# A change to a kernel

A Trainium2 kernel in raw Bass. Each change is traced through the code before it is run; then its result is given, and at the end why.

## The inputs

The reference program's inputs, by name, type and shape:

~~~text
x: float32 [32, 64, 1024]
itok_B_0_15: int32 [32]
condB_coeff: float32 [32]
mask_Bx4096x4096_ik1: int32 [32, 1024, 1024]
L0_cond_weights: float32 [16, 64, 64]
L0_cond2_W: float32 [1024, 1024]
L0_cond2_b: float32 [1024]
L0_ffn_w_int: int8 [1024, 1024]
L0_ffn_w_scale: float32 []
L0_ffn_bias: float32 [1024]
~~~

## The kernel

This version passes the check below. Parts that the changes do not touch are left out, as marked.

~~~python
from contextlib import ExitStack
import numpy as np
import concourse.bass as bass
from concourse import mybir
F32 = mybir.dt.float32
F32R = mybir.dt.float32r
BF16 = mybir.dt.bfloat16
I32 = mybir.dt.int32
I8 = mybir.dt.int8
U32 = mybir.dt.uint32
ALU = mybir.AluOpType
ACT = mybir.ActivationFunctionType
AX = mybir.AxisListType
P = 128
B, C, L = 32, 64, 1024
PAIRS = B * C // P
LAST = PAIRS - 1
HALF = L // 2
KC = L // P
QT = L // 4
TAU = QT + 2
TOPK = 6
NCOND = 16
MAGIC = 12582912.0
STEPS = 2 * KC
CHUNKS = PAIRS * STEPS
R = 10
LEAD = 2
ODD_STORED = tuple(range(3, LAST, 2))
LATE_STORED = (0, 1)
LATE_TOP = LAST - 3
LATE_AT = {(9, 0): 1, (11, 0): 0}
ON_CHIP = (2, 4, 6, 8, 10, 12, 14)
STORED = tuple(sorted(ODD_STORED + LATE_STORED))
FWD_AT, EYE_AT, B2_AT, INV_AT = 0, QT, QT + P // 2, QT + P // 2 + KC
TABLE = INV_AT + TAU
ROW = L + B + 1
GAP = 104.0
KEEP = 0.8
HALVES = tuple((k, i) for k in range(KC) for i in range(2))
FIRST_LINEAR = (0, 1, 1, 1, 2, 1, 2, 2, 1, 2, 2, 1, 0, 0, 0, 0)
OWN_LINEAR = (1, 2, 1, 2, 1, 2, 1, 1, 1, 0, 0, 0, 0, 0, 0, 0)
AHEAD_LINEAR = (0, 0, 0, 0, 0, 0, 0, 0, 0, 0, 0, 0, 0, 1, 1, 2)
DVE_STEPS = (1, 3, 4, 6, 12, 13)
DVE_FIRST = (1, 3, 5, 8, 12, 13)
SIGNS_AHEAD = 4
POOL_WEIGHTS = 2
def bf16_words(a):
    bits = np.ascontiguousarray(a, dtype=np.float32).view(np.uint32)
    half = ((bits + 0x7FFF + ((bits >> 16) & 1)) >> 16).astype(np.uint16)
    return np.ascontiguousarray(half).view(np.int32)
def screen_tables():
    t = np.arange(QT) + 0.5
    k = 2 * np.arange(QT) + 1
    w = 2 * np.pi / L
    fwd = np.cos(w * np.outer(t, k)).reshape(2, P, QT).transpose(1, 0, 2).reshape(P, 2 * QT)
    inv = np.zeros((P, 2, TAU))
    inv[:, :, :QT + 1] = (2 / L * np.cos(w * np.outer(k, np.arange(QT + 1)))).reshape(2, P, QT + 1).transpose(1, 0, 2)
    return bf16_words(fwd), bf16_words(inv.reshape(P, 2 * TAU)), np.eye(P, dtype=np.float32)
def wait(eng, sem, value):
    if value > 0:
        eng.wait_ge(sem, value)
def by_dve(t):
    if t >= CHUNKS - 2:
        return t == CHUNKS - 1
    if t == 1:
        return True
    return (t - LEAD) % STEPS in (DVE_STEPS if t >= STEPS + LEAD else DVE_FIRST)
def dve_signs(t):
    return sum(by_dve(u) for u in range(t + 1))
def act_signs(t):
    return sum(not by_dve(u) for u in range(t + 1))
def linear_halves(p, s):
    own = FIRST_LINEAR if p == 0 else OWN_LINEAR
    first = sum(own[:s]) + (sum(AHEAD_LINEAR) if p > 0 else 0)
    halves = [(p, first + j) for j in range(own[s])]
    if p < LAST:
        halves += [(p + 1, sum(AHEAD_LINEAR[:s]) + j) for j in range(AHEAD_LINEAR[s])]
    return halves
LAST_PARTS = (slice(0, HALF), slice(HALF, HALF + QT), slice(HALF + QT, L))
def rows_of(b):
    return slice(C * b, C * b + C)
def adaln_attn_ffn(nc, x_in, itok, mask, cond_w, w2t, wqt, consts, tables, t_eye, out):
    x_rows = x_in.rearrange("(n a) c t -> n (a c) t", a=2)
    out_rows = out.rearrange("(n a) c t -> n (a c) t", a=2)
    mask_units = mask.rearrange("b (u p k) o -> (b u) p k o", k=2, p=P)
    x1_dram = nc.dram_tensor("x1_scratch", (PAIRS, P, L), F32, kind="Internal").ap()
    with ExitStack() as ctx:
        place = {}
        def sb(name, shape, dt):
            place[name] = -(-nc.sbuf_base // 32) * 32
            return ctx.enter_context(nc.sbuf_tensor(name, shape, dt))
        def over(earlier, name, shape, dt, skip=0):
            return nc.alloc_sbuf_tensor_at(name, shape, dt, offset=place[earlier] + skip)
        def ps(name, shape):
            return ctx.enter_context(nc.psum_tensor(name, shape, F32))
        def sem(name):
            return ctx.enter_context(nc.semaphore(name))
        w_hi, w_lo = sb("w_hi", [P, KC, L], F32R), sb("w_lo", [P, KC, L], F32R)
        w_raw = over("w_lo", "w_raw", [P, KC, L], F32)
        h2t = sb("h2t", [P, PAIRS, KC, P], F32)
        ring = sb("ring", [P, R, L], F32R)
        ring_i = over("ring", "ring_i", [P, R, L], I32)
        xs = [sb(f"xs{q}", [P, KC, 4, C], F32R) for q in range(2)]
        xw = sb("xw", [P, KC, P], F32R)
        x_odd = sb("x_odd", [P, L], F32)
        x_keep = [sb(f"x_keep{i}", [P, L], F32) for i in range(len(ON_CHIP))]
        y = over("h2t", "y", [P, L], F32, LAST * 4 * L)
        front = (LAST - 1) * 4 * L
        bias_row = over("h2t", "bias_row", [P, L], F32, (LAST - 2) * 4 * L)
        eye = sb("eye", [P, P], F32)
        cond = [sb(f"cond{q}", [P, P], F32) for q in range(2)]
        const = sb("const", [P, B + 1], F32)
        tok = sb("tok", [1, B], I32)
        table = over("h2t", "table", [P, TABLE], I32, front)
        fwd = table[:, FWD_AT:FWD_AT + QT].bitcast(BF16).rearrange("p (c q) -> p c q", c=2)
        eye16 = table[:, EYE_AT:EYE_AT + P // 2].bitcast(BF16)
        bias2 = sb("bias2", [P, KC], F32)
        inv = table[:, INV_AT:INV_AT + TAU].bitcast(BF16).rearrange("p (c q) -> p c q", c=2)
        ones = sb("ones", [P, 1], BF16)
        fold = over("h2t", "fold", [P, QT], BF16, front + 2368)
        folded_t = over("h2t", "folded_t", [P, 2, P], BF16, front + 2880)
        power_t = over("h2t", "power_t", [P, 2, P], BF16, front + 3392)
        odd_back = over("h2t", "odd_back", [P, QT], F32, front + 2880)
        other, gap = sb("other", [P, 1], F32), sb("gap", [P, 1], F32)
        clear = sb("clear", [P, 1], BF16)
        flag = sb("flag", [1, 1], I32)
        top = sb("top", [P, 8], F32)
        neg_top = sb("neg_top", [P, 1], F32)
        expo = sb("expo", [P, 8], F32)
        exp_sum = sb("exp_sum", [P, 1], F32)
        prob = sb("prob", [P, 8], F32)
        lag = sb("lag", [P, 8], U32)
        part_sum = sb("part_sum", [P, 4], F32)
        product = over("h2t", "product", [P, QT], F32, front + 2368)
        bit_u = over("h2t", "bit_u", [P, 10, 8], U32, front + 2368)
        bit, bit_not = (over("h2t", name, [P, 10, 8], F32, front + at) for name, at in (("bit", 2688), ("bit_not", 3008)))
        spare = [over(f"xs{q}", f"spare{q}", [P, 2, L], F32) for q in range(2)]
        amax_cols = sb("amax_cols", [P, PAIRS + 2], F32)
        both_rows = sb("both_rows", [P, C], F32)
        magic = sb("magic", [P, 1], F32)
        scalars = sb("scalars", [P, 72], F32)
        amax, amax_all, zero, rest, quot, xsc, inv_scale, both32 = (
            over("scalars", name, [P, 1], F32, 32 * i) for i, name in enumerate(
                ["amax", "amax_all", "zero", "rest", "quot", "xsc", "inv_scale", "both32"]))
        both = over("scalars", "both", [P, 1], BF16, 32 * 8)
# ... lines 147 to 165 left out
        def last_part(j):
            return (ab[:, 0, :], ab[:, 1, 0:QT], dif[0][:, 0, 0:QT])[j]
        odd_front = ab[:, 1, 0:QT]
        def quarters(bank):
            return ab[:, bank, :].rearrange("p (k r) -> p k r", k=4)
        def w_bf(k):
            return w_bf_a[:, k, :] if k < KC // 2 else w_bf_b[:, k - KC // 2, :]
        def w_i8(k):
            return w_words[k // (KC // 2)][:].bitcast(I8)[:, k % (KC // 2), :]
        def x_of(pair):
            if pair in LATE_STORED:
                return x_late[LATE_STORED.index(pair)]
            return x_keep[ON_CHIP.index(pair)] if pair in ON_CHIP else x_odd
        def h2_of(pair):
            return h2t[:, pair].rearrange("p k r -> p (k r)")
        def x1_of(pair):
            return back[:, STORED.index(pair), :] if pair in STORED else x_of(pair)[:]
        tok_in, table_in, eye_in, row_in = map(sem, ["tok_in", "table_in", "eye_in", "row_in"])
        bias2_sb = sem("bias2_sb")
# ... lines 185 to 213 left out
        def high_done(k):
            return (w_hi_pool, k + 1) if k < POOL_WEIGHTS else (w_hi_act, k + 1 - POOL_WEIGHTS)
        block = ctx.enter_context(nc.Block())
        @block.sync
        def _(sp):
            def load_mask(u):
                wait(sp, sign_used, 2 * u + 2 - R)
                i = 2 * u % R
                if u == CHUNKS // 2 - 1:
                    sp.dma_start(ring_i[:, i, :], mask_units[u][:, 0, :]).then_inc(mask_in[u % (R // 2)], 16)
                    sp.dma_start(ring_i[:, i + 1, :], mask_units[u][:, 1, :]).then_inc(last_mask_in, 16)
                    return
                sp.dma_start(ring_i[:, i:i + 2, :], mask_units[u]).then_inc(mask_in[u % (R // 2)], 16)
            def load_cond(pair, b):
                v = sp.value_load(tok[0:1, 2 * pair + b:2 * pair + b + 1], min_val=0, max_val=NCOND - 1)
                if b == 0:
                    wait(sp, y_mm, pair - 1)
                sp.dma_start(cond[pair % 2][rows_of(b), rows_of(b)], cond_w[v]).then_inc(cond_in[pair % 2], 16)
            def load_w(k):
                sp.dma_start(w_raw[:, k, :], w2t[:, k, :]).then_inc(w_in[k], 16)
# ... lines 234 to 286 left out
        def _(pe):
            def keep_warm(count, dst, data):
                for _ in range(count):
                    pe.matmul(dst, data[:, 0:P], data, start=True, stop=True)
            def cond_y(m, dst=ab):
                pe.wait_ge(x_in_s[m % 2], 16 * (m // 2 + 1))
                pe.wait_ge(cond_in[m % 2], 32 * (m // 2 + 1))
                if m > 1:
                    pe.wait_ge(xt_hi_sb, 2 * m)
                    pe.wait_ge(xt_lo_sb, 2 * m)
                for i in range(2):
                    mm = pe.matmul(dst[:, i, :], cond[m % 2][:], x_of(m)[:, i * HALF:(i + 1) * HALF], start=True, stop=True)
                mm.then_inc(y_mm, 1)
            def fold_transposed(n):
                pe.wait_ge(fold_sb, n + 1)
                pe.wait_ge(y_sb, n + 1)
                for c in range(2):
                    mm = pe.matmul(quarters(0)[:, c, :], fold[:, c * P:(c + 1) * P], eye16[:], start=True, stop=True)
                mm.then_inc(dt_mm, 1)
            def spectrum(n):
                pe.wait_ge(dt_sb, n + 1)
                for j in range(2):
                    for c in range(2):
                        mm = pe.matmul(quarters(1)[:, j, :], fwd[:, c, j * P:(j + 1) * P], folded_t[:, c, :],
                                       start=(c == 0), stop=(c == 1))
                mm.then_inc(f_mm, 1)
            def odd_correlation(n):
                pe.wait_ge(sq_sb, n + 1)
                for j in range(2):
                    mm = pe.matmul(ab[:, 0, 0:TAU], power_t[:, j, :], inv[:, j, :], start=(j == 0), stop=(j == 1))
                mm.then_inc(corr_mm, 1)
            def count_clear(n):
                pe.wait_ge(clear_sb, n + 1)
                pe.matmul(ab[0:1, 0, 0:1], clear[:], ones[:], start=True, stop=True).then_inc(flag_mm, 1)
            def transpose_x1(n):
                if n > 0:
                    pe.wait_ge(x1_sb, n + 1)
                if n > 0:
                    wait(pe, ht_sb, 2 * (n - 1))
                for half in range(2):
                    if n == 0:
                        pe.wait_ge(x1_half, half + 1)
                    for c in range(4):
                        k = 4 * half + c
                        mm = pe.transpose(quarters(half)[:, c, :], x_of(n)[:, 2 * P * (k // 2) + k % 2:2 * P * (k // 2 + 1):2], eye[:])
                    mm.then_inc(xt_mm, 1)
            def transpose_h2(o, half, bank):
                pe.wait_ge(s_sb, 2 * o + 2)
                for c in range(4):
                    k = 4 * half + c
                    mm = pe.transpose(quarters(bank)[:, c, :], h2t[:, o, k, :], eye[:])
                mm.then_inc(ht_mm, 1)
            def transpose_last_h2():
                pe.wait_ge(s_sb, B - 1)
                pe.wait_ge(ht_sb, 2 * LAST)
                for half in range(2):
                    for c in range(4):
                        mm = pe.transpose(quarters(half)[:, c, :], h2t[:, LAST, 4 * half + c, :], eye[:])
                    mm.then_inc(ht_mm, 1)
            def difference(p, s):
                t = STEPS * p + s
                par, c = s // KC, s % KC
                if s == 0 or p == 0 and s == KC // 2:
                    halves = 2 if p > 0 or s > 0 else 1
                    pe.wait_ge(xt_hi_sb, 2 * p + halves)
                    pe.wait_ge(xt_lo_sb, 2 * p + halves)
                if c == 0:
                    wait(pe, s_sb, 2 * p + par - 1)
                if c == 0 and p == 0:
                    pe.wait_ge((const_sb, bias_sb)[par], 1)
                if by_dve(t):
                    pe.wait_ge(dve_sign, dve_signs(t))
                else:
                    pe.wait_ge(act_sign, act_signs(t))
                lhs = xs[p % 2][:, c, 2 * par:2 * par + 2, :].rearrange("p a r -> p (a r)")
                for i in range(2):
                    mm = pe.matmul(dif[par][:, i, :], lhs, ring[:, t % R, i * HALF:(i + 1) * HALF],
                                   start=(c == 0), stop=(c == KC - 1))
                mm.then_inc(sign_used, 1)
            def linear(p, h):
                k, i = HALVES[h]
                if h == 0:
                    wait(pe, lin_sb, p)
                if h % 8 == 0:
                    pe.wait_ge(xw_sb, 2 * p + h // 8 + 1)
                    pe.wait_ge(xt_lo_sb, 2 * p + h // 8 + 1)
                if p == 0 and i == 0:
                    pe.wait_ge(*high_done(k))
                    pe.wait_ge(w_lo_sb, k + 1)
                if h == 0 and p == 0:
                    pe.wait_ge(y_sb, 2)
                lo = xs[p % 2][:, k, 1:3, :].rearrange("p a r -> p (a r)")
                cols = slice(i * HALF, (i + 1) * HALF)
                pe.matmul(lin[:, i, :], xw[:, k, :], w_hi[:, k, cols], start=(k == 0), stop=False)
                pe.matmul(lin[:, i, :], xw[:, k, :], w_lo[:, k, cols], start=False, stop=False)
                mm = pe.matmul(lin[:, i, :], lo, w_hi[:, k, cols], start=False, stop=(k == KC - 1))
                if h == len(HALVES) - 1:
                    mm.then_inc(lin_mm, 1)
            def spread_row():
                pe.wait_ge(ones_sb, 2)
                pe.wait_ge(row_in, 16)
                pe.matmul(dif[0][:, 1, 0:B + 1], ones_row[:], row[:, L:ROW], start=True, stop=True).then_inc(row_mm, 1)
                for i in range(2):
                    mm = pe.matmul(dif[1][:, i, :], ones_row[:], row[:, i * HALF:(i + 1) * HALF], start=True, stop=True)
                mm.then_inc(row_mm, 1)
            pe.wait_ge(warm_sb, 1)
            keep_warm(10, dif[0][:, 0, :], warm[:])
            cond_y(0)
            spread_row()
            pe.wait_ge(table_in, 16)
            fold_transposed(0)
            keep_warm(3, dif[0][:, 0, :], warm[:])
            spectrum(0)
            keep_warm(3, dif[0][:, 0, :], warm[:])
            odd_correlation(0)
            keep_warm(4, dif[0][:, 0, :], warm[:])
            count_clear(0)
            cond_y(1, lin)
            keep_warm(4, dif[0][:, 0, :], warm[:])
            pe.wait_ge(eye_in, 16)
            transpose_x1(0)
            keep_warm(6, dif[0][:, 0, :], warm[:])
            for p in range(PAIRS):
                o, n, m = p - 1, p + 1, p + 2
                for s in range(STEPS):
                    difference(p, s)
                    for pair, h in linear_halves(p, s):
                        linear(pair, h)
                    if s == 2 and n < PAIRS:
                        fold_transposed(n)
                    if s == 4 and n < PAIRS:
                        spectrum(n)
                    if s == 6 and o >= 0:
                        if n < PAIRS:
                            pe.wait_ge(sq_sb, n + 1)
                        transpose_h2(o, 0, 1)
                    if s == 6 and n < PAIRS:
                        odd_correlation(n)
                    if s == 8 and n < PAIRS:
                        count_clear(n)
                    if s == 8 and o >= 0:
                        pe.wait_ge(ht_sb, 2 * o + 1)
                        transpose_h2(o, 1, 1)
                    if s == 11 and n < PAIRS:
                        transpose_x1(n)
                    if s == 14 and m < PAIRS:
                        cond_y(m)
                    if s == 12 and p == LAST:
                        transpose_last_h2()
            pe.wait_ge(lin_sb, PAIRS)
            pe.wait_ge(rows_sb, 2)
            for half in range(2):
                pe.wait_ge((last_dif_act, last_dif_dve)[half], 1)
                for k in range(4 * half, 4 * half + 4):
                    mm = pe.matmul(lin[:, half, (k % 4) * C:(k % 4 + 1) * C], last_dif[:, k * P:(k + 1) * P],
                                   both_rows[:], start=True, stop=True)
                mm.then_inc(last_t, 1)
            pe.wait_ge(wq_dve, 1)
            keep_warm(20, dif[0][:, 0, :], w_bf(0)[:, 0:HALF])
            pe.wait_ge(wq_dve, 4)
            pe.wait_ge(wq_act, 4)
            for pair in range(PAIRS):
                dst, b = prod[pair % 4], pair % 2
                if pair == 0:
                    for k in range(KC):
                        if k % 2 == 0:
                            pe.wait_ge(first_q, k // 2 + 1)
                        for i in range(2):
                            mm = pe.matmul(dst[:, i, :], q8[:, b, k, :], w_bf(k)[:, i * HALF:(i + 1) * HALF],
                                           start=(k == 0), stop=(k == KC - 1))
                    mm.then_inc(mm_done, 1)
                    continue
                pe.wait_ge(q_sb, pair)
                wait(pe, acc_sb, pair - 3)
                if pair == LAST:
                    for j, cols in enumerate(LAST_PARTS):
                        if j == 2:
                            pe.wait_ge(acc_sb, 13)
                        for k in range(KC):
                            mm = pe.matmul(last_part(j), q8[:, b, k, :], w_bf(k)[:, cols], start=(k == 0), stop=(k == KC - 1))
                        mm.then_inc(last_mm, 1)
                    continue
                for i in range(2):
                    for k in range(KC):
                        mm = pe.matmul(dst[:, i, :], q8[:, b, k, :], w_bf(k)[:, i * HALF:(i + 1) * HALF],
                                       start=(k == 0), stop=(k == KC - 1))
                mm.then_inc(mm_done, 1)
        @block.scalar
        def _(act):
            def evac_y(m, src=ab):
                act.wait_ge(y_mm, m + 1)
                wait(act, x1_sb, m)
                nc.scalar.activation(y[:].rearrange("p (n c) -> p n c", n=2), src[:], ACT.Copy).then_inc(y_sb, 1)
            def evac_folded(n):
                act.wait_ge(dt_mm, n + 1)
                wait(act, f_mm, n)
                nc.scalar.activation(folded_t[:], quarters(0)[:, 0:2, :], ACT.Copy).then_inc(dt_sb, 1)
            def squares(n):
                act.wait_ge(f_mm, n + 1)
                wait(act, corr_mm, n)
                nc.scalar.activation(power_t[:], quarters(1)[:, 0:2, :], ACT.Square).then_inc(sq_sb, 1)
            def exponentials(n):
                act.wait_ge(top_sb, n + 1)
                nc.scalar.activation(expo[:, 0:TOPK], top[:, 0:TOPK], ACT.Exp, bias=neg_top[:, 0:1],
                                     accum_out=exp_sum[:, 0:1]).then_inc(exp_sb, 1)
            def xt_high(n, half):
                act.wait_ge(xt_mm, 2 * n + half + 1)
                nc.scalar.activation(xs[n % 2][:, 4 * half:4 * half + 4, 0:4:3, :],
                                     quarters(half).rearrange("p k (a r) -> p k a r", a=2), ACT.Copy).then_inc(xt_hi_sb, 1)
            def side_by_side(n, half):
                wait(act, lin_mm, n)
                ks = slice(4 * half, 4 * half + 4)
                act.wait_ge(xt_hi_sb, 2 * n + half + 1)
                nc.scalar.activation(xw[:, ks, :].rearrange("p k (a r) -> p k a r", a=2), xs[n % 2][:, ks, 0:4:3, :],
                                     ACT.Copy).then_inc(xw_sb, 1)
            def convert(t):
                if t < CHUNKS and not by_dve(t):
                    act.wait_ge(mask_in[t // 2 % (R // 2)], 16 * (t // R + 1))
                    nc.scalar.activation(ring[:, t % R, :], ring_i[:, t % R, :], ACT.Copy, scale=2.0, bias=-1.0)\
                        .then_inc(act_sign, 1)
            def evac_linear(p):
                act.wait_ge(lin_mm, p + 1)
                if 0 <= LATE_TOP - p < len(LATE_STORED):
                    act.wait_ge(late_stored[LATE_TOP - p], 16)
                if p == LAST - 2:
                    act.wait_ge(xb_sb, LAST - 1)
                if p == LAST - 1:
                    act.wait_ge(x1_sb, PAIRS)
                if p == LAST:
                    act.wait_ge(wq_dve, KC // 2)
                nc.scalar.activation(h2_of(p).rearrange("p (n c) -> p n c", n=2), lin[:], ACT.Copy).then_inc(lin_sb, 1)
            def integer_weights(k):
                act.wait_ge(wq_in[k // (KC // 2)], 16)
                nc.scalar.activation(w_bf(k), w_i8(k), ACT.Copy).then_inc(wq_act, 1)
            def weights_high(k):
                act.wait_ge(w_in[k], 16)
                nc.scalar.activation(w_hi[:, k, :], w_raw[:, k, :], ACT.Copy).then_inc(w_hi_act, 1)
            def load_x(pair):
                if x_of(pair) is x_odd:
                    wait(act, odd_stored, 16 * sum(o < pair for o in ODD_STORED))
                act.dma_start(x_of(pair)[:], x_rows[pair]).then_inc(x_in_s[pair % 2], 16)
            def store_odd(n):
                act.wait_ge(xb_sb, n + 1)
                act.dma_start(x1_dram[n], x_of(n)[:]).then_inc(odd_stored, 16)
            def store_late(i):
                act.wait_ge(xb_sb, LATE_STORED[i] + 1)
                act.dma_start(x1_dram[LATE_STORED[i]], x_late[i][:]).then_inc(late_stored[i], 16)
            load_x(0)
            act.dma_start(table[:], tables).then_inc(table_in, 16)
            act.dma_start(row[:], consts).then_inc(row_in, 16)
            act.dma_start(eye[:], t_eye).then_inc(eye_in, 16)
            act.wait_ge(tok_in, 16)
            act.wait_ge(pool_const, 2)
            v = act.value_load(tok[0:1, 1:2], min_val=0, max_val=NCOND - 1)
            act.dma_start(cond[0][rows_of(1), rows_of(1)], cond_w[v]).then_inc(cond_in[0], 16)
            load_x(1)
            act.wait_ge(y_mm, 1)
            nc.scalar.activation(y[:, HALF:L], ab[:, 1, :], ACT.Copy).then_inc(y_half, 1)
            act.wait_ge(odd_sb, 2)
            nc.scalar.activation(y[:, 0:HALF], ab[:, 0, :], ACT.Copy).then_inc(y_sb, 1)
            evac_folded(0)
            squares(0)
            act.wait_ge(row_mm, 1)
            nc.scalar.activation(const[:], dif[0][:, 1, 0:B + 1], ACT.Copy).then_inc(const_sb, 1)
            convert(0)
            act.wait_ge(row_mm, 2)
            nc.scalar.activation(bias_row[:].rearrange("p (n c) -> p n c", n=2), dif[1][:], ACT.Copy).then_inc(bias_sb, 1)
            convert(2)
            load_x(2)
            exponentials(0)
            for half in range(2):
                xt_high(0, half)
            evac_y(1, lin)
            for half in range(2):
                side_by_side(0, half)
            for p in range(PAIRS):
                o, n, m = p - 1, p + 1, p + 2
                for s in range(STEPS):
                    if s == 3 and n < PAIRS:
                        evac_folded(n)
                    if s == 5 and n < PAIRS:
                        squares(n)
                    if s == 10 and n < PAIRS:
                        exponentials(n)
                    if s == (12 if p == 0 else 9):
                        evac_linear(p)
                    if s == 12 and n < PAIRS:
                        for half in range(2):
                            xt_high(n, half)
                            side_by_side(n, half)
                    if s == 6 and p > 0 and m < PAIRS:
                        load_x(m)
                    if s == 15 and m < PAIRS:
                        evac_y(m)
                    if s == 15 and n in ODD_STORED:
                        store_odd(n)
                    if (p, s) in LATE_AT:
                        store_late(LATE_AT[p, s])
                    if p > 0 or s + LEAD >= SIGNS_AHEAD:
                        convert(STEPS * p + s + LEAD)
                    if p == 0 and s in (2, 4, 5, 7, 8, 9):
                        weights_high({2: 2, 4: 3, 5: 4, 7: 5, 8: 6, 9: 7}[s])
            act.wait_ge(sign_used, CHUNKS)
            nc.scalar.activation(last_dif[:, 0:HALF], dif[1][:, 0, :], ACT.Copy).then_inc(last_dif_act, 1)
            for k in range(KC // 2, KC):
                integer_weights(k)
            act.wait_ge(scales, 1)
            def round_h2(pair):
                src = h2t[:, pair].rearrange("p k r -> p (k r)")
                if pair == 0:
                    for j in range(1, 4):
                        cols = slice(j * QT, (j + 1) * QT)
                        nc.scalar.activation(rnd[:, 0, cols], src[:, cols], ACT.Identity, bias=magic[:, 0:1],
                                             scale=inv_scale[:, 0:1]).then_inc(first_rnd, 1)
                    return
                if pair == 2:
                    act.wait_ge(first_q, 4)
                wait(act, q_sb, pair - 2)
                nc.scalar.activation(rnd[:, pair % 2, :], src, ACT.Identity, bias=magic[:, 0:1],
                                     scale=inv_scale[:, 0:1]).then_inc(rnd_sb, 1)
            def evac(pair):
                act.wait_ge(mm_done, pair + 1)
                wait(act, scaled_sb, pair - 1)
                nc.scalar.activation(acc[:, pair % 2, :].rearrange("p (n c) -> p n c", n=2), prod[pair % 4][:],
                                     ACT.Copy).then_inc(acc_sb, 1)
            for pair in range(PAIRS):
                round_h2(pair)
                if pair >= 2:
                    evac(pair - 2)
            evac(PAIRS - 2)
            act.wait_ge(scaled_sb, PAIRS - 2)
            for j, cols in enumerate(LAST_PARTS):
                act.wait_ge(last_mm, j + 1)
                nc.scalar.activation(acc[:, 1, cols], last_part(j), ACT.Copy)\
                    .then_inc(last_acc, 1)
        @block.vector
        def _(dve):
            def folds(m):
                wait(dve, dt_mm, m)
                if m == 0:
                    dve.wait_ge(y_half, 1)
                    first = ab[:, 0, :]
                else:
                    dve.wait_ge(corr_mm, m)
                    dve.wait_ge(xt_lo_sb, 2 * m)
                    dve.wait_ge(y_sb, m + 1)
                    first = y[:, 0:HALF]
                nc.vector.tensor_tensor(odd_back[:], first[:, QT:HALF], y[:, HALF + QT:L], ALU.subtract)\
                    .then_inc(odd_sb, 1)
                nc.vector.tensor_tensor(odd_front, first[:, 0:QT], y[:, HALF:HALF + QT], ALU.subtract).then_inc(odd_sb, 1)
                dve.wait_ge(odd_sb, 2 * m + 2)
                nc.vector.tensor_tensor(fold[:], odd_front, odd_back[:, ::-1], ALU.subtract).then_inc(fold_sb, 1)
            def screen(n):
                dve.wait_ge(corr_mm, n + 1)
                nc.vector.tensor_reduce(other[:], ab[:, 0, 1:QT + 1], AX.X, ALU.max, apply_absolute_value=True)\
                    .then_inc(other_sb, 1)
                dve.wait_ge(other_sb, n + 1)
                nc.vector.scalar_tensor_tensor(out=gap[:], in0=ab[:, 0, 0:1], scalar=KEEP, in1=other[:],
                                               op0=ALU.mult, op1=ALU.subtract).then_inc(gap_sb, 1)
                dve.wait_ge(gap_sb, n + 1)
                nc.vector.tensor_scalar(clear[:], gap[:], GAP, None, ALU.is_ge).then_inc(clear_sb, 1)
            def whole_softmax(n):
# ... lines 649 to 651 left out
                def step(ins):
                    done[0] += 1
                    ins.then_inc(general, 1)
                    return done[0]
                def again():
                    dve.sem_clear(general)
                    done[0] = 0
# ... lines 659 to 695 left out
                with dve.Fori(0, TOPK) as i:
# ... lines 697 to 712 left out
                    dve.sem_clear(general)
            def make_x1(n):
                dve.wait_ge(flag_mm, n + 1)
                nc.vector.tensor_copy(flag[:], ab[0:1, 0, 0:1]).then_inc(flag_sb, 1)
                dve.wait_ge(flag_sb, n + 1)
                rows = dve.value_load(flag[0:1, 0:1])
                with dve.If(rows < P):
                    whole_softmax(n)
                    if n == 0:
                        dve.nop().then_inc(x1_half, 1)
                        dve.nop().then_inc(x1_half, 1)
                with dve.Else():
                    if n == 0:
                        nc.vector.tensor_tensor(x_of(0)[:, 0:HALF], x_of(0)[:, 0:HALF], y[:, 0:HALF], ALU.add)\
                            .then_inc(x1_half, 1)
                        nc.vector.tensor_tensor(x_of(0)[:, HALF:L], x_of(0)[:, HALF:L], y[:, HALF:L], ALU.add)\
                            .then_inc(x1_half, 1)
                        dve.nop().then_inc(top_sb, 1)
                        dve.wait_ge(x1_half, 2)
                    else:
                        nc.vector.tensor_tensor(x_of(n)[:], x_of(n)[:], y[:], ALU.add).then_inc(general, 1)
                        dve.nop().then_inc(top_sb, 1)
                        dve.wait_ge(general, 1)
                        dve.sem_clear(general)
                dve.nop().then_inc(x1_sb, 1)
            def xt_low(n):
                for half in range(2):
                    dve.wait_ge(xt_hi_sb, 2 * n + half + 1)
                    ks = slice(4 * half, 4 * half + 4)
                    nc.vector.tensor_tensor(xs[n % 2][:, ks, 1:3, :],
                                            quarters(half).rearrange("p k (a r) -> p k a r", a=2),
                                            xs[n % 2][:, ks, 0:4:3, :].bitcast(F32), ALU.subtract).then_inc(xt_lo_sb, 1)
            def add_bias(n):
                if n == 0:
                    dve.wait_ge(bias_sb, 1)
                dve.wait_ge(xt_mm, 2 * n + 2)
                nc.vector.tensor_tensor(x_of(n)[:], x_of(n)[:], bias_row[:], ALU.add).then_inc(xb_sb, 1)
            def convert(t):
                if t < CHUNKS and by_dve(t):
                    if t == CHUNKS - 1:
                        dve.wait_ge(last_mask_in, 16)
                    else:
                        dve.wait_ge(mask_in[t // 2 % (R // 2)], 16 * (t // R + 1))
                    nc.vector.tensor_scalar(ring[:, t % R, :], ring_i[:, t % R, :], 2.0, -1.0, ALU.mult, ALU.add)\
                        .then_inc(dve_sign, 1)
            def add_difference(b):
                dve.wait_ge(lin_sb, b // 2 + 1)
                dve.wait_ge(sign_used, KC * b + KC)
                r, other_rows = rows_of(b % 2), rows_of(1 - b % 2)
                part = h2_of(b // 2)[r, :].rearrange("p (n c) -> p n c", n=2)
                nc.vector.scalar_tensor_tensor(out=part, in0=dif[b % 2][r], scalar=const[r, b:b + 1], in1=part,
                                               op0=ALU.mult, op1=ALU.add).then_inc(own_sb, 1)
                dve.wait_ge(own_sb, b + 1)
                nc.vector.scalar_tensor_tensor(out=part, in0=dif[b % 2][other_rows], scalar=const[r, b:b + 1], in1=part,
                                               op0=ALU.mult, op1=ALU.add).then_inc(s_sb, 1)
            def evac_h2(o, half, bank):
                dve.wait_ge(ht_mm, 2 * o + half + 1)
                ks = slice(4 * half, 4 * half + 4)
                nc.vector.tensor_tensor(h2t[:, o, ks, :], quarters(bank),
                                        bias2[:, ks].unsqueeze(2).broadcast_to([P, 4, P]), ALU.add).then_inc(ht_sb, 1)
            def abs_max(o):
                dve.wait_ge(ht_sb, 2 * o + 2)
                nc.vector.tensor_reduce(amax_cols[:, o:o + 1], h2t[:, o].rearrange("p k r -> p (k r)"), AX.X,
                                        ALU.max, apply_absolute_value=True).then_inc(amax_sb, 1)
            def abs_max_of(part, column):
                nc.vector.tensor_reduce(amax_cols[:, column:column + 1], part, AX.XY, ALU.max,
                                        apply_absolute_value=True).then_inc(amax_sb, 1)
            def weights_low(k):
                dve.wait_ge(*high_done(k))
                nc.vector.tensor_tensor(w_lo[:, k, :], w_raw[:, k, :], w_hi[:, k, :].bitcast(F32), ALU.subtract)\
                    .then_inc(w_lo_sb, 1)
            def rows_of_last():
                nc.vector.tensor_tensor(both_rows[:], eye[:, 0:C], eye[:, C:P], ALU.add).then_inc(rows_sb, 1)
                dve.wait_ge(rows_sb, 1)
                nc.vector.tensor_scalar(both_rows[:], both_rows[:], const[:, B - 1:B], None, ALU.mult)\
                    .then_inc(rows_sb, 1)
            def add_bias_late(pair):
                dve.wait_ge(bias_late_in, 16)
                nc.vector.tensor_tensor(x_of(pair)[:], x_of(pair)[:], bias_late[:], ALU.add).then_inc(xb_sb, 1)
            def integer_weights(k):
                dve.wait_ge(wq_in[k // (KC // 2)], 16)
                nc.vector.tensor_copy(w_bf(k), w_i8(k)).then_inc(wq_dve, 1)
            nc.vector.memset(warm[:], 1.0).then_inc(warm_sb, 1)
            nc.vector.memset(top[:], 0.0)
            nc.vector.memset(neg_top[:], 0.0)
            folds(0)
            convert(1)
            screen(0)
            make_x1(0)
            weights_low(0)
            xt_low(0)
            convert(3)
            folds(1)
            convert(5)
            dve.wait_ge(const_sb, 1)
            dve.wait_ge(table_in, 16)
            nc.vector.tensor_copy(bias2[:], table[:, B2_AT:B2_AT + KC].bitcast(F32)).then_inc(bias2_sb, 1)
            dve.wait_ge(bias2_sb, 1)
            dve.wait_ge(eye_in, 16)
            for p in range(PAIRS):
                o, n, m = p - 1, p + 1, p + 2
                for s in range(STEPS):
                    if p == 1 and s == 5:
                        add_bias(0)
                    if p == 1 and s == 6:
                        add_bias(1)
                    if p == 1 and s == 8:
                        rows_of_last()
                    if s == 0 and o >= 0:
                        add_difference(2 * p - 1)
                    if p > 0 or s + LEAD > SIGNS_AHEAD + 1:
                        convert(STEPS * p + s + LEAD)
                    if p == 0 and s in (0, 3, 5, 6, 8, 9, 10):
                        weights_low({0: 1, 3: 2, 5: 3, 6: 4, 8: 5, 9: 6, 10: 7}[s])
                    if s == 5 and o >= 1:
                        abs_max(o - 1)
                    if s == 7 and n < PAIRS:
                        screen(n)
                    if s == 7 and o >= 0:
                        evac_h2(o, 0, 1)
                    if s == 8 and n < PAIRS:
                        make_x1(n)
                    if s == 9 and o >= 0:
                        evac_h2(o, 1, 1)
                    if s == 10 and p > 0:
                        add_difference(2 * p)
                    if s == 11 and p == LAST:
                        abs_max(o)
                    if s == 12 and n < PAIRS:
                        xt_low(n)
                    if s == 13 and p == 0:
                        add_difference(0)
                    if s == 12 and p == LAST:
                        for half in range(2):
                            evac_h2(LAST, half, half)
                        dve.wait_ge(ht_sb, 2 * LAST + 2)
                        abs_max_of(h2t[:, LAST, :, 0:C], LAST)
                    if s == 13 and 1 < n < LAST - 1:
                        add_bias(n)
                    if s == 15 and m < PAIRS:
                        folds(m)
                    if p == LAST and s in (2, 3, 4, 6):
                        integer_weights({2: 0, 3: 1, 4: 2, 6: 3}[s])
            dve.wait_ge(sign_used, CHUNKS)
            nc.vector.tensor_copy(last_dif[:, HALF:L], dif[1][:, 1, :]).then_inc(last_dif_dve, 1)
            for half in range(2):
                ks = slice(4 * half, 4 * half + 4)
                dve.wait_ge(last_t, half + 1)
                nc.vector.tensor_tensor(h2t[:, LAST, ks, C:P],
                                        lin[:, half, 0:4 * C].rearrange("p (k r) -> p k r", k=4),
                                        h2t[:, LAST, ks, C:P], ALU.add)\
                    .then_inc(ht_sb, 1)
                dve.wait_ge(ht_sb, 2 * LAST + half + 3)
                abs_max_of(h2t[:, LAST, ks, C:P], PAIRS + half)
            dve.wait_ge(amax_sb, PAIRS + 2)
            nc.vector.tensor_reduce(amax[:], amax_cols[:], AX.X, ALU.max).then_inc(amax_row_sb, 1)
            dve.wait_ge(amax_all_sb, 1)
            nc.vector.tensor_scalar(zero[:], amax_all[:], 0.0, None, ALU.is_equal)
            nc.vector.tensor_scalar(quot[:], amax_all[:], 1.0 / 127.0, None, ALU.mult).then_inc(sc_sb, 1)
            dve.wait_ge(sc_sb, 1)
            nc.vector.scalar_tensor_tensor(out=rest[:], in0=quot[:], scalar=-128.0, in1=amax_all[:],
                                           op0=ALU.mult, op1=ALU.add).then_inc(sc_sb, 1)
            dve.wait_ge(sc_sb, 2)
            nc.vector.tensor_tensor(rest[:], rest[:], quot[:], ALU.add).then_inc(sc_sb, 1)
            dve.wait_ge(sc_sb, 3)
            nc.vector.scalar_tensor_tensor(out=quot[:], in0=rest[:], scalar=1.0 / 127.0, in1=quot[:],
                                           op0=ALU.mult, op1=ALU.add).then_inc(sc_sb, 1)
            dve.wait_ge(sc_sb, 4)
            nc.vector.tensor_tensor(xsc[:], quot[:], zero[:], ALU.add).then_inc(sc_sb, 1)
            dve.wait_ge(sc_sb, 5)
            nc.vector.reciprocal(inv_scale[:], xsc[:]).then_inc(scales, 1)
            dve.wait_ge(scales, 1)
            def quantize(pair):
                b = pair % 2
                wait(dve, mm_done, pair - 1)
                if pair == 0:
                    src = h2t[:, 0].rearrange("p k r -> p (k r)")
                    for j in range(4):
                        cols = slice(j * QT, (j + 1) * QT)
                        part = rnd[:, 0, cols]
                        if j == 0:
                            nc.vector.tensor_scalar(part, src[:, cols], inv_scale[:, 0:1], MAGIC, ALU.mult, ALU.add)\
                                .then_inc(own_rnd, 1)
                            dve.wait_ge(own_rnd, 1)
                        else:
                            dve.wait_ge(first_rnd, j)
                        nc.vector.tensor_scalar(part, part, MAGIC + 127.0, MAGIC - 127.0, ALU.min, ALU.max)\
                            .then_inc(first_low, 1)
                        dve.wait_ge(first_low, j + 1)
                        nc.vector.tensor_scalar(q8[:, 0, 2 * j:2 * j + 2].rearrange("p k r -> p (k r)"), part,
                                                MAGIC, None, ALU.subtract).then_inc(first_q, 1)
                    nc.vector.tensor_tensor(both[:], xsc[:], const[:, B:B + 1], ALU.mult).then_inc(sc_sb, 1)
                    dve.wait_ge(sc_sb, 6)
                    nc.vector.tensor_copy(both32[:], both[:]).then_inc(sc_sb, 1)
                    dve.wait_ge(sc_sb, 7)
                    return
                dve.wait_ge(rnd_sb, pair)
                nc.vector.tensor_scalar(rnd[:, b, :], rnd[:, b, :], MAGIC + 127.0, MAGIC - 127.0, ALU.min, ALU.max)\
                    .then_inc(low_sb, 1)
                dve.wait_ge(low_sb, pair)
                nc.vector.tensor_scalar(q8[:, b].rearrange("p k r -> p (k r)"), rnd[:, b, :], MAGIC, None,
                                        ALU.subtract).then_inc(q_sb, 1)
            def finish(pair):
                b = pair % 2
                dve.wait_ge(acc_sb, pair + 1)
                wait(dve, res_sb, pair - 1)
                nc.vector.tensor_scalar(scaled[:, b, :], acc[:, b, :], both32[:, 0:1], None, ALU.mult)\
                    .then_inc(scaled_sb, 1)
                dve.wait_ge(scaled_sb, pair + 1)
                if pair in STORED:
                    dve.wait_ge(x1_back[STORED.index(pair)], 16)
                nc.vector.tensor_tensor(x1_of(pair), scaled[:, b, :], x1_of(pair), ALU.add).then_inc(res_sb, 1)
# ... lines 925 to 941 left out
        def _(pool):
            for q in range(2):
                nc.gpsimd.memset(cond[q][:], 0.0).then_inc(pool_const, 1)
            nc.gpsimd.memset(ones_row[:], 1.0).then_inc(ones_sb, 1)
            nc.gpsimd.memset(ones[:], 1.0).then_inc(ones_sb, 1)
            nc.gpsimd.memset(magic[:], MAGIC)
            for k in range(POOL_WEIGHTS):
                pool.wait_ge(w_in[k], 16)
                nc.gpsimd.tensor_copy(w_hi[:, k, :], w_raw[:, k, :]).then_inc(w_hi_pool, 1)
            pool.wait_ge(amax_row_sb, 1)
            nc.gpsimd.partition_all_reduce(amax_all[:], amax[:], P, bass.bass_isa.ReduceOp.max).then_inc(amax_all_sb, 1)
def kernel(x, itok_B_0_15, condB_coeff, mask_Bx4096x4096_ik1, L0_cond_weights, L0_cond2_W, L0_cond2_b,
# ... lines 954 to 957 left out
    def rows_to_partitions(a):
        return np.ascontiguousarray(a.reshape(KC, P, L).transpose(1, 0, 2))
    def row_pairs_to_partitions(a):
        return np.ascontiguousarray(a.reshape(KC // 2, P, 2, L).transpose(1, 0, 2, 3).reshape(P, KC, L))
# ... lines 962 to 975 left out
    args = [nc.dram_tensor(f"in_{k}", a.shape, mybir.dt.from_np(a.dtype), kind="ExternalInput").ap()
            for k, a in arrays.items()]
    out = nc.dram_tensor("out", (B, C, L), F32, kind="ExternalOutput").ap()
# ... lines 979 to 982 left out
~~~

## The check

Each version is built for the chip and then run in the instruction-level simulator with its race detector on. The run must end, and the outputs must be finite and agree with the reference within bounds. A version can fail by a data race, a semaphore race, a deadlock, NaN or inf, wrong values, a read of memory that it has not written, or a refusal by the build. The simulator fills memory that was never written with NaN and refuses most reads of bytes that still belong to an earlier tile.

## Change 1, to the kernel above

~~~diff
--- before.py
+++ after.py
@@ -38,11 +38,12 @@
 GAP = 104.0
 KEEP = 0.8
 HALVES = tuple((k, i) for k in range(KC) for i in range(2))
-FIRST_LINEAR = (0, 1, 1, 1, 2, 1, 2, 2, 1, 2, 2, 1, 0, 0, 0, 0)
+FIRST_LINEAR = (0, 0, 0, 1, 2, 1, 2, 2, 1, 2, 2, 2, 1, 0, 0, 0)
+SECOND_LINEAR = (2, 2, 2, 2, 2, 2, 2, 1, 1, 0, 0, 0, 0, 0, 0, 0)
 OWN_LINEAR = (1, 2, 1, 2, 1, 2, 1, 1, 1, 0, 0, 0, 0, 0, 0, 0)
 AHEAD_LINEAR = (0, 0, 0, 0, 0, 0, 0, 0, 0, 0, 0, 0, 0, 1, 1, 2)
-DVE_STEPS = (1, 3, 4, 6, 12, 13)
-DVE_FIRST = (1, 3, 5, 8, 12, 13)
+DVE_STEPS = (1, 3, 4, 6, 10, 11)
+DVE_FIRST = (1, 3, 5, 10, 11, 14)
 SIGNS_AHEAD = 4
 POOL_WEIGHTS = 2
 def bf16_words(a):
@@ -71,10 +72,10 @@
 def act_signs(t):
     return sum(not by_dve(u) for u in range(t + 1))
 def linear_halves(p, s):
-    own = FIRST_LINEAR if p == 0 else OWN_LINEAR
-    first = sum(own[:s]) + (sum(AHEAD_LINEAR) if p > 0 else 0)
+    own = (FIRST_LINEAR, SECOND_LINEAR, OWN_LINEAR)[min(p, 2)]
+    first = sum(own[:s]) + (sum(AHEAD_LINEAR) if p > 1 else 0)
     halves = [(p, first + j) for j in range(own[s])]
-    if p < LAST:
+    if 0 < p < LAST:
         halves += [(p + 1, sum(AHEAD_LINEAR[:s]) + j) for j in range(AHEAD_LINEAR[s])]
     return halves
 LAST_PARTS = (slice(0, HALF), slice(HALF, HALF + QT), slice(HALF + QT, L))
@@ -412,22 +413,22 @@
                     difference(p, s)
                     for pair, h in linear_halves(p, s):
                         linear(pair, h)
+                    if s == 0 and n < PAIRS:
+                        fold_transposed(n)
                     if s == 2 and n < PAIRS:
-                        fold_transposed(n)
+                        spectrum(n)
                     if s == 4 and n < PAIRS:
-                        spectrum(n)
-                    if s == 6 and o >= 0:
+                        odd_correlation(n)
+                    if s == 4 and o >= 0:
                         if n < PAIRS:
                             pe.wait_ge(sq_sb, n + 1)
                         transpose_h2(o, 0, 1)
                     if s == 6 and n < PAIRS:
-                        odd_correlation(n)
-                    if s == 8 and n < PAIRS:
                         count_clear(n)
-                    if s == 8 and o >= 0:
+                    if s == 6 and o >= 0:
                         pe.wait_ge(ht_sb, 2 * o + 1)
                         transpose_h2(o, 1, 1)
-                    if s == 11 and n < PAIRS:
+                    if s == 9 and n < PAIRS:
                         transpose_x1(n)
                     if s == 14 and m < PAIRS:
                         cond_y(m)
@@ -562,15 +563,17 @@
             for p in range(PAIRS):
                 o, n, m = p - 1, p + 1, p + 2
                 for s in range(STEPS):
+                    if s == 1 and n < PAIRS:
+                        evac_folded(n)
                     if s == 3 and n < PAIRS:
-                        evac_folded(n)
-                    if s == 5 and n < PAIRS:
                         squares(n)
+                    if s == 9 and n < PAIRS:
+                        exponentials(n)
+                    if s == 9 and p > 0:
+                        evac_linear(p)
+                    if s == 13 and p == 0:
+                        evac_linear(p)
                     if s == 10 and n < PAIRS:
-                        exponentials(n)
-                    if s == (12 if p == 0 else 9):
-                        evac_linear(p)
-                    if s == 12 and n < PAIRS:
                         for half in range(2):
                             xt_high(n, half)
                             side_by_side(n, half)
@@ -820,27 +823,29 @@
                         rows_of_last()
                     if s == 0 and o >= 0:
                         add_difference(2 * p - 1)
+                    if p == 0 and s in (0, 3, 5, 6, 8, 9, 10):
+                        weights_low({0: 1, 3: 2, 5: 3, 6: 4, 8: 5, 9: 6, 10: 7}[s])
                     if p > 0 or s + LEAD > SIGNS_AHEAD + 1:
                         convert(STEPS * p + s + LEAD)
-                    if p == 0 and s in (0, 3, 5, 6, 8, 9, 10):
-                        weights_low({0: 1, 3: 2, 5: 3, 6: 4, 8: 5, 9: 6, 10: 7}[s])
-                    if s == 5 and o >= 1:
+                    if s == 4 and o >= 1:
                         abs_max(o - 1)
-                    if s == 7 and n < PAIRS:
+                    if s == 5 and n < PAIRS:
                         screen(n)
+                    if s == 5 and o >= 0:
+                        evac_h2(o, 0, 1)
+                    if s == 6 and n < PAIRS:
+                        make_x1(n)
                     if s == 7 and o >= 0:
-                        evac_h2(o, 0, 1)
-                    if s == 8 and n < PAIRS:
-                        make_x1(n)
-                    if s == 9 and o >= 0:
                         evac_h2(o, 1, 1)
-                    if s == 10 and p > 0:
+                    if s == 10 and p == LAST:
+                        add_difference(2 * p)
+                    if s == 11 and 0 < p < LAST:
                         add_difference(2 * p)
                     if s == 11 and p == LAST:
                         abs_max(o)
-                    if s == 12 and n < PAIRS:
+                    if s == 10 and n < PAIRS:
                         xt_low(n)
-                    if s == 13 and p == 0:
+                    if s == 14 and p == 0:
                         add_difference(0)
                     if s == 12 and p == LAST:
                         for half in range(2):
~~~

### Trace

1. Hunks, in order.
 a. Tables: `FIRST_LINEAR` is shifted, `SECOND_LINEAR` is new, and `DVE_STEPS`/`DVE_FIRST` redistribute sign conversion (ring slots, `dve_sign`, `act_sign`).
 b. `linear_halves`: pair 1 gets its own table, and nothing runs ahead of it during p=0 (`lin`, `xw`).
 c. PE: `fold_transposed` moves to s=0, `spectrum` to 2, `odd_correlation` and `transpose_h2(o,0,1)` to 4, `count_clear` and `transpose_h2(o,1,1)` to 6, `transpose_x1` to 9 (`ab` banks 0 and 1).
 d. ACT: `evac_folded` goes to 1, `squares` 3, `exponentials` 9, `evac_linear` 9 (13 for p=0), `xt_high`/`side_by_side` 10.
 e. DVE: `weights_low` goes before `convert`; `abs_max` 4, `screen` and `evac_h2(o,0,1)` 5, `make_x1` 6, `evac_h2(o,1,1)` 7, `xt_low` 10, `add_difference(2p)` 11 (10 for LAST, 14 for p=0).
 No buffer or shape is new.

2. Linear counts. `FIRST_LINEAR` running sums after s=3..12 are 1,3,4,6,8,9,11,13,15,16. `SECOND_LINEAR` is 14+1+1=16. `OWN_LINEAR` is 12, and `AHEAD_LINEAR` adds 4. Pair 1 starts at first=0 and p=0 gives it nothing. For p=1, `0 < p` adds pair 2 halves 0..3, and p=2 then starts at 4. Pair 15 gets 4 from p=14 and 12 of its own. Each pair gets halves 0..15 once, in order, so `start` and `stop` hold.

3. Sign schedule. For t<18, `(t-2)%16` in (1,3,5,10,11,14) gives DVE t=3,5,7,12,13,16, plus t=1. The prelude converts 1,3,5 on DVE and 0,2 on ACT. The DVE loop starts at s=4 (t=6) and the ACT loop at s=2 (t=4). Is some early t missed? t=4 is ACT's and t=3,5 are in the DVE prelude, so none. Later pairs give DVE offsets 3,5,6,8,12,13. t=254 stays on ACT, and 255 on DVE with `last_mask_in`. Both engines convert in ascending t, so `dve_signs(t)` and `act_signs(t)` match.
 Ring reuse: unit u+5 waits `sign_used >= 2u+2`, so both slots of unit u have been consumed whoever converted them.

4. p=0, s=10 is the tightest spot. ACT runs `xt_high(1,0)`, then `side_by_side(1,0)` waits `lin_mm >= 1`, which PE raises at s=12. Can PE get there with ACT stopped? t=10 and t=11 were converted at ACT steps 8 and 9. t=12 is DVE's, at DVE step 10. At that step DVE runs `weights_low(7)`, `convert(12)`, then `xt_low(1)`, which blocks on `xt_hi_sb` 3 and 4. `weights_low(7)` needs `weights_high(7)`, at ACT step 9. PE s=11 issues halves 13,14, needing `w_lo_sb` 8; it is available. PE s=12 issues half 15 and increments `lin_mm`. ACT resumes, DVE resumes, and t=13 follows at DVE step 11. The possible cycle is open.

5. Early p=0. PE s=0 `fold_transposed(1)` waits `fold_sb` 2 and `y_sb` 2. `folds(1)` on DVE needs `dt_mm` 1, `corr_mm` 1, `xt_lo_sb` 2 and `y_sb` 2, all from the prelude. ACT step 1 takes `dt_mm` 2, PE s=2 takes `dt_sb` 2, ACT step 3 squares, PE s=4 takes `sq_sb` 2.
 PE s=6 `count_clear(1)` needs DVE step 5, after `weights_low(3)`; its high part is at ACT step 4. `transpose_x1(1)` at s=9 needs DVE step 6, after `weights_low(4)` (ACT step 5). Part of the SP queue is left out. Does PE demand a weight earlier than before? Old half 6 (k=3) came at s=6, with up to 7 `sign_used`; the new count_clear demand also comes after 7. Old k=4 came at s=7, with up to 8; the new demand for it is at half 8, s=8. Old k=2 came with up to 5, and the squares chain at s=4 also stands at 5. No weight is demanded with fewer consumed signs.

6. The softmax branch: DVE may block in `make_x1(n)` at step 6 until ACT's `exponentials(n)` at step 9 (`whole_softmax` is partly left out). ACT steps 6..8 convert t up to 16p+10, whose mask load needs `sign_used` 16p+2, already passed. At p=0 ACT also needs `w_in[5]` and `w_in[6]`. PE can reach 10 signs before half 10 needs `w_lo_sb` 6, matching the old bound for k=6. ACT step 9 places `exponentials` before `evac_linear`, so p=14's `x1_sb >= PAIRS` cannot hold back the exponential that precedes it.

7. `ab` banks for a middle p. The Trainium skill's PSUM page says two engines on one bank and quadrant at once collide, so each handover needs a semaphore.
 - Bank 0: `evac_y(n)` read is closed by `y_sb`; `fold_transposed` write; `evac_folded` read is closed by `dt_sb` before spectrum, hence before `odd_correlation`; screen reads are closed through `other_sb`, `gap_sb`, `clear_sb`; the flag read is closed by `x1_sb` before `transpose_x1`.
 - Bank 1: `odd_front` is closed by `fold_sb`; spectrum write; squares read is closed by `sq_sb` before `transpose_h2(o,0,1)`; `evac_h2` half 0 is closed by `ht_sb >= 2*o+1`; half 1 by `ht_sb >= 2*(n-1)` = 2p in `transpose_x1`.
 - `cond_y(m)` waits `xt_hi_sb` and `xt_lo_sb` 2m, covering both readers. ACT and DVE read different halves, since `xt_low` follows `xt_hi_sb` of its half.
 - p=15 has no `sq_sb` wait. Bank 1's last readers are `xt_high(15)` and `xt_low(15)`; `difference(15,0)` waits for 32 of each.

8. `lin` and `xw`. `side_by_side(n)` waits `lin_mm` n: pair 0 ends at s=12, pair 1 at s=8, others at s=8. `linear(1,0)` waits `lin_sb` 1 (ACT step 13), `xw_sb` 3 and `xt_lo_sb` 3. Ahead halves at s=13 wait `lin_sb` p+1 from ACT step 9. `evac_linear(0)` after `xt_high(1)` touches `h2t[0]` and `lin` only.

9. `dif` handover. `add_difference(2p)` at DVE step 11 waits `lin_sb` p+1 and `sign_used` 16p+8; PE's p+1, s=0 waits `s_sb` 2p+1. At p=0 it sits at step 14, after ACT's step 13 is reachable: t=13 came at DVE step 11, and `convert(16)` precedes it. At p=15 step 10, `lin_sb` 16 needs `wq_dve` 4, met at DVE step 6; PE s=12 then gets `s_sb` 31.

10. Overlays at `front`. `evac_linear(14)` waits `x1_sb` 16, after every table, `fold` and `power_t` read for pair 15. `folds(m)` writes `odd_back` over `folded_t` and `power_t` only after `corr_mm` m. `bias_row` is overwritten after `xb_sb` 14, reached at p=12. `abs_max(o-1)` at step 4 waits `ht_sb` 2o from the previous pair.

11. Weighing. The riskiest change is `side_by_side(1,0)` at ACT step 10 before pair 0's linear ends; it is closed by t=12 belonging to DVE and by `weights_low` and `convert(12)` preceding `xt_low`. Arithmetic is the same. Remaining doubt lies in the omitted SP lines. The forecast is a pass.

Verdict before the run: it passes the check (chance of passing: 86 in 100).

### Result

The version read memory that it had not written, or went out of bounds.

~~~text
RuntimeError: Attempt to read data for sbuf tensor ring (id: 10) accessed memory that's potentially conflicting with
  - ring_i_50 (line 95, 
~~~

## Trying a fix

The message, cut after "line 95,", says that a read of `ring` met bytes last written through `ring_i`: an unconverted mask slot. The slot's number is not printed, but the code yields t=0. `by_dve(0)` computes `(0 - LEAD) % STEPS` = 14, and the change's `DVE_FIRST` now holds 14, so t=0 is assigned to DVE. The `convert(0)` in the ACT prelude then does nothing. DVE's prelude converts only 1, 3 and 5, and its loop starts at t=6. PE's `difference(0, 0)` waits `dve_sign` for `dve_signs(0)` = 1, which `convert(1)` supplies, and reads raw slot 0. Step 3 listed t=1 and 3 upward but missed this wrap. A repair can give t=0 to ACT while t=16 stays with DVE. The rule in `by_dve` serves converters and counts alike, so mending it there suffices; no other t is below `LEAD` but 1.

~~~diff
--- before.py
+++ after.py
@@ -65,6 +65,6 @@
     if t >= CHUNKS - 2:
         return t == CHUNKS - 1
-    if t == 1:
-        return True
+    if t < LEAD:
+        return t == 1
     return (t - LEAD) % STEPS in (DVE_STEPS if t >= STEPS + LEAD else DVE_FIRST)
 def dve_signs(t):
~~~

With `t < LEAD` handled apart, ACT's prelude converts 0 and 2 and DVE's converts 1, 3 and 5, so `act_signs(0)` is 1 and `dve_signs(1)` is 1, each raised by its own conversion. The new table and t=16 are unchanged. The risk is a later fault hidden by this early stop, in the moved steps or the left-out SP queue. The recounted waits of p=0, p=1 and p=15 show no cycle, so a pass is likely. Chance of passing: 87 in 100.

The patched version passed the check.

The pass confirms that handling `t < LEAD` apart gives each early chunk a converter on the engine whose count PE awaits; the patched version was not run on a chip. The patch cures the fault, adds no wait and gives up no part of the change: both tables and the moved steps stand. The 14 in `DVE_FIRST` is another place to mend, at the price of taking t=16 from the Vector engine.

## Why change 1 failed

The rule that decides the case is that a chunk is converted only when the engine to which `by_dve` assigns it also calls `convert` for it. The guard `not by_dve(t)` makes the Scalar call do nothing otherwise, and PE's semaphore wait counts signs without naming a slot. Before the change `DVE_FIRST` held no 14, so the wrapped remainder of t=0 fell to the Scalar engine, whose prelude converts it.

A chip would be harmed by the code's own logic: raw int32 mask words enter the matmul as floats. Every later `dve_signs` target is also one above the real count. At t=12 PE wants 6 and has 5. The sixth, t=13, stands behind `xt_low(1)`, which needs `xt_high(1, 1)`, queued behind `side_by_side(1, 0)`, which needs pair 0's last linear half after t=12: a hang (not run).

The trace in hindsight. Step 3 went wrong. It mapped offset 14 to t=16 only. It asked whether an early t was missed, but checked only t=3, 4 and 5, and it took "0,2 on ACT" from the prelude's calls without putting `convert(0)` through its guard. Evaluating `by_dve(0)` with the printed constants would have shown the fault.

Step 3's close, that `dve_signs(t)` and `act_signs(t)` match, is false: the Vector count is one short from the start. Step 4 inherits this. Its release of PE at t=12 by `convert(12)` gives 5 increments against a wait for 6, so the cycle it declared open is closed in the failing version.

Steps 5 and 6 inherit it as well. At t=5 PE wants 4 signs from the Vector engine, so it needs `convert(7)`, which stands behind `weights_low(3)`. At t=7 it wants 5, so it needs `convert(12)`, which stands behind `weights_low(7)`. Weights are therefore demanded with fewer consumed signs than before, against the close of step 5, and while DVE is blocked in `make_x1(1)` PE cannot reach the 10 signs of step 6. Step 9's account of p=0, that t=13 came at DVE step 11 and Scalar step 13 is reachable, takes over the release of step 4 and falls with it. Step 11 named the place of step 4 as the riskiest and rested on the same count.

With the count restored, the patched version ran to its end, so the releases at p=0 that steps 4 and 5 describe held in that run. The result does not show whether the run took the `whole_softmax` branch of step 6, whose code is partly left out. The trace named no second fault, and the run showed none.

To carry over. When a table indexed by `(t - LEAD) % STEPS` changes, evaluate the predicate for every t below LEAD, where the remainder wraps. Then match each converted t against a call on the engine it is assigned to, prelude included, and against the semaphore target counts.
